# A change to a kernel

A Trainium2 kernel in raw Bass. Each change is traced through the code before it is run; then its result is given, and at the end why.

## The inputs

From the reference program:

~~~python
kernel_name = 'mk_macaron_d1_jaxref_r4_b3d023'
~~~

The reference program's inputs, by name, type and shape:

~~~text
L0_attn_x: float32 [2, 4096, 256]
L0_attn_Wk: float32 [256, 256]
L0_attn_bk: float32 [256]
L0_attn_Wv: float32 [256, 256]
L0_attn_bv: float32 [256]
L0_attn_ln_g: float32 [256]
L0_attn_ln_b: float32 [256]
L0_attn_Wo: float32 [256, 256]
L0_attn_bo: float32 [256]
L0_ffn_W_r: float32 [256, 256]
L0_ffn_W_k: float32 [256, 256]
L0_ffn_W_v: float32 [256, 256]
L0_ffn_mu_r: float32 [256]
L0_ffn_mu_k: float32 [256]
~~~

## The kernel

This version passes the check below. Parts that the changes do not touch are left out, as marked.

~~~python
from contextlib import ExitStack
import concourse.bass as bass
from concourse import mybir
F32 = mybir.dt.float32
F32R = mybir.dt.float32r
BF16 = mybir.dt.bfloat16
I32 = mybir.dt.int32
ALU = mybir.AluOpType
ACT = mybir.ActivationFunctionType
P = 128
LN_EPS = 1e-5
NORM_EPS = 1e-12
STAT = 6
def need(engine, semaphore, count):
    if isinstance(count, int) and count <= 0:
        return
    engine.wait_ge(semaphore, count)
def rounds(engine, n, before, peel, body):
    def has(done, left):
        return lambda b, d: b + d >= -2 * done and b + d < 2 * (left + 1)
    for done in range(before):
        body(done, has(done, peel))
    with engine.Fori(before, n - peel) as j:
        body(j, has(before, peel))
    for left in reversed(range(peel)):
        body(n - 1 - left, has(n, left))
def at(j, b, d):
    return j + (b + d) // 2, (b + d) % 2
def macaron(nc, x, w_kv, w_o, w_r, w_k, w_v, columns, out):
    B, L, D = x.shape
    FC = D // P
    NT = L // P
    Q = D // 4
    CT = 4
    DT = 2
    CW = CT * P
    NJ = NT // CT
    NP = NT // 2
    NS = B * NJ
    MS = B * NP
    assert B == 2 and D == 2 * P and L % CW == 0
    with ExitStack() as ctx:
        def sb(name, shape, dt=F32):
            return ctx.enter_context(nc.sbuf_tensor(name, shape, dt))
        def sem(name):
            return ctx.enter_context(nc.semaphore(name))
# ... lines 47 to 60 left out
        ident = sb("ident", [P, P])
        upto = sb("upto", [P, P])
        after = sb("after", [P, P])
# ... lines 64 to 88 left out
        gate, gated = (gating_buffers[:, i, :].rearrange("p (t n) -> p t n", n=D) for i in range(2))
        n_st = sb("n_st", [P, 2, 4, STAT])
        n_mv = sb("n_mv", [P, 2, 4, 2])
        n_var = sb("n_var", [P, 2, 4])
# ... lines 93 to 97 left out
        m_xnT = sb("m_xnT", [P, FC, 2 * P])
        ksq = sb("ksq", [P, 2, D])
        ksum = sb("ksum", [P, 2, 2 * Q])
        knorm = sb("knorm", [P, 2, Q])
# ... lines 102 to 107 left out
        bound = kact[:, :, :].rearrange("p b (t n) -> p b t n", n=D)
        ret = sb("ret", [P, 2, 2, D])
        normed = sb("normed", [P, 2, D])
        normedT = sb("normedT", [P, FC, 2 * P])
        bank = [ctx.enter_context(nc.psum_tensor(f"bank{i}", [P, 2, 512], F32)) for i in range(4)]
        k_ps, v_ps = bank[1][:, :, :], bank[3][:, :, :]
        transpose_banks, receptance_banks = ([bank[i][:, :, :], bank[2 - i][:, :, :]] for i in (0, 2))
        v_flat = v_ps.rearrange("p h n -> p (h n)")
        v_tok = v_ps.rearrange("p h (t n) -> p (h t) n", n=D)
        t_bank = bank[0][:, 0, :].rearrange("p (f t) -> p f t", f=FC)
        o_bank = bank[0][:, 1, :].rearrange("p (t n) -> p t n", t=2)
        keys = [bank[1][:, b, :].rearrange("p (t n) -> p t n", t=2) for b in range(2)]
        values = [bank[2][:, b, :].rearrange("p (t n) -> p t n", t=2) for b in range(2)]
        memory = [bank[3][:, b, 0:D] for b in range(2)]
        def tiles(tile, n):
            return res[:, bass.ds(tile * D, n * D)].rearrange("p (t n) -> p t n", n=D)
        def rows(dram, b, j, n):
            return dram[b, bass.ds(j * (n * P), n * P), :].rearrange("(t p) n -> p t n", p=P)
        consts_in = sem("consts_in")
        wo_in = sem("wo_in")
        wkv_in = sem("wkv_in")
        consts_pool = sem("consts_pool")
        setup = sem("setup")
        lnb_folded = sem("lnb_folded")
# ... lines 132 to 135 left out
        shift_zeroed = sem("shift_zeroed")
        table_loaded = sem("table_loaded")
        x_in = [sem(f"x_in{b}") for b in range(2)]
        x_out = [sem(f"x_out{b}") for b in range(2)]
        FFN_SEMS = ["st_done", "stats_done", "var_done", "rstd_done", "shift_done", "xn_done", "xn_act_done", "T_done", "carry_done", "xnT_done",
                    "diff_done", "xk_done", "xkhi_done", "xklo_done", "xr_done", "xrhi_done", "xrlo_done", "k_done",
                    "relu_done", "kact_done", "kacthi_done", "kactlo_done", "r_done", "gate_done", "v_done", "gated_done",
                    "res_done"]
        ffn_sems = [{n: sem(f"f{i}_{n}") for n in FFN_SEMS} for i in range(2)]
        MEM_SEMS = ["st_done", "mv_done", "var_done", "std_done", "rstd_done", "scales_done", "xn_done", "T_done", "xnT_done",
                    "res_done", "K_done", "V_done", "ksq_done", "khalf_done", "ksum_done", "knorm_done", "kmax_done",
                    "kinv_done", "khat_done", "normed_done", "nT_done", "normedT_done", "O_done", "x_done"]
        m = {n: sem(f"m_{n}") for n in MEM_SEMS}
        def for_tiles(name):
            return [sem(f"m_{name}{i}_done") for i in range(2)]
        bprod_done, bhalf_done, bound_done = for_tiles("bprod"), for_tiles("bhalf"), for_tiles("bound")
        rprod_done, rhalf_done, ret_done = for_tiles("rprod"), for_tiles("rhalf"), for_tiles("ret")
        upto_done, after_done = for_tiles("upto"), for_tiles("after")
        def capped(count):
            return min(count, MS) if isinstance(count, int) else count
        def x_ready(engine, stage, b, j):
            if stage == 0:
                engine.wait_ge(x_in[b], 16 * (j + 1))
            else:
                engine.wait_ge(m["x_done"], 2 * CT // 2 * j + b + CT // 2 + 1)
        block = ctx.enter_context(nc.Block())
        def additions(engine, operations, done):
            for o, a, b, op in operations:
                last = engine.tensor_tensor(o, a, b, op)
            last.then_inc(done, 1)
        def bind_sum(engine, j, b, i):
            bind_halves(engine, j, b, i)
            bind_total(engine, j, b, i)
# ... lines 169 to 189 left out
        def ret_sum(engine, j, b, i):
            ret_halves(engine, j, b, i)
            ret_total(engine, j, b, i)
# ... lines 193 to 204 left out
        def ret_total(engine, j, b, i):
            s = 2 * j + b
            engine.wait_ge(rhalf_done[i], s + 1)
            need(engine, m["normed_done"], s - 1)
            additions(engine, [(ret[:, b, i, :], rhalf[:, i, 0, :, :].rearrange("p c n -> p (c n)"),
                                rhalf[:, i, 1, :, :].rearrange("p c n -> p (c n)"), ALU.add)], ret_done[i])
        @block.sync
        def _(sp):
            def load_x(b, j):
                sp.dma_start(tiles(b * NT + j * CT, CT), rows(x, b, j, CT)).then_inc(x_in[b], 16)
            load_x(0, 0)
            sp.dma_start(cols[:, :], columns).then_inc(consts_in, 16)
# ... lines 217 to 225 left out
            done = ffn_sems[1]["res_done"]
            with sp.Fori(0, NJ) as j:
                for b in range(2):
                    sp.wait_ge(done, 2 * j + b + 1)
                    sp.dma_start(rows(out, b, j, CT), tiles(b * NT + j * CT, CT)).then_inc(x_out[b], 16)
            for b in range(2):
                sp.wait_ge(x_out[b], 16 * NJ)
        @block.vector
        def _(dve):
            own_steps = 0
            def own(instruction):
                nonlocal own_steps
                own_steps += 1
                instruction.then_inc(setup, 1)
                dve.wait_ge(setup, own_steps)
            def split_weights_high():
                dve.wait_ge(consts_in, 16 * 4)
                own(nc.vector.tensor_scalar(wffn[:, 2, :, :], wffn[:, 2, :, :], 0.5, None, ALU.mult))
                own(nc.vector.tensor_copy(wffn_hi[:, :, :, :], wffn[:, :, :, :]))
            def split_weights_low(first, end):
                nc.vector.tensor_tensor(wffn_lo[:, first:end, :, :], wffn[:, first:end, :, :],
                                        wffn_hi[:, first:end, :, :].bitcast(F32), ALU.subtract).then_inc(weights_ready, 1)
# ... lines 248 to 261 left out
            def ffn(stage):
# ... lines 263 to 265 left out
                def stats(j, b):
                    x_ready(dve, stage, b, j)
                    t = tiles(b * NT + j * CT, CT)
                    for i in range(CT):
                        last = nc.vector.bn_stats(st[:, b, i, :], t[:, i, :])
                    last.then_inc(e["st_done"], 1)
                def aggregate(j, b):
                    for i in range(CT):
                        last = nc.vector.bn_aggr(mv[:, b, i, :], st[:, b, i, :])
                    last.then_inc(e["stats_done"], 1)
                def normalize(j, b):
                    s = 2 * j + b
                    dve.wait_ge(e["rstd_done"], s + 1)
                    need(dve, e["T_done"], s - 1)
                    nc.vector.scalar_tensor_tensor(shift[:, b, DT:], mv[:, b, DT:, 0], -1.0, rstd[:, b, DT:],
                                                   ALU.mult, ALU.mult).then_inc(e["shift_done"], 1)
                    t = tiles(b * NT + j * CT, CT)
                    for i in range(DT):
                        last = nc.vector.tensor_scalar(xn[:, b, i, :], t[:, i, :], mv[:, b, i, 0:1], rstd[:, b, i:i + 1],
                                                       ALU.subtract, ALU.mult)
                    last.then_inc(e["xn_done"], 1)
                def difference(j, b):
                    s = 2 * j + b
                    dve.wait_ge(e["xnT_done"], s + 1)
                    need(dve, e["xr_done"], FC * s)
                    nc.vector.tensor_tensor(diff[:, :, :], xnT[:, b, :, 1:CW + 1], xnT[:, b, :, 0:CW],
                                            ALU.subtract).then_inc(e["diff_done"], 1)
                def mix(j, b, f, dst, mu, read, done):
                    s = 2 * j + b
                    dve.wait_ge(e["diff_done"], s + 1)
                    for semaphore in read:
                        need(dve, e[semaphore], s)
                    nc.vector.scalar_tensor_tensor(dst[:, f, :], diff[:, f, :], mu[:, f:f + 1], xnT[:, b, f, 0:CW],
                                                   ALU.mult, ALU.add).then_inc(e[done], 1)
                def square_low(j, b, o):
                    s = 2 * j + b
                    dve.wait_ge(e["kacthi_done"], 2 * s + o + 1)
                    nc.vector.tensor_tensor(kact_lo[:, o, :], kact[:, o, :], kact_hi[:, o, :].bitcast(F32),
                                            ALU.subtract).then_inc(e["kactlo_done"], 1)
                def gating(j, b):
                    s = 2 * j + b
                    dve.wait_ge(e["gate_done"], s + 1)
                    dve.wait_ge(e["v_done"], s + 1)
                    need(dve, e["res_done"], s)
                    nc.vector.tensor_tensor(gated, v_tok, gate, ALU.mult).then_inc(e["gated_done"], 1)
                def mix_key(j, b, f):
                    mix(j, b, f, xk, muk, ["xkhi_done", "xklo_done"], "xk_done")
                def mix_receptance(j, b, f):
                    mix(j, b, f, xr, mur, ["xrhi_done", "xrlo_done"], "xr_done")
                def own_wait(s):
                    dve.wait_ge(e["st_done"], s + 1)
                    nc.vector.memset(spare[:, :], 0.0)
                def stats_of(j, b):
                    stats(j, b)
                    own_wait(2 * j + b)
                    aggregate(j, b)
                def first_mix(meanwhile):
                    difference(0, 0)
                    mix_key(0, 0, 0)
                    mix_key(0, 0, 1)
                    meanwhile()
                    mix_receptance(0, 0, 0)
                    mix_receptance(0, 0, 1)
                def body(j, has):
                    for b in range(2):
                        nj, nb = at(j, b, 1)
                        mixing = has(b, 1)
                        if has(b, 2):
                            normalize(j + 1, b)
                        if has(b, -1):
                            gating(*at(j, b, -1))
                        if mixing:
                            difference(nj, nb)
                            mix_key(nj, nb, 0)
                            mix_key(nj, nb, 1)
                        square_low(j, b, 0)
                        square_low(j, b, 1)
                        if mixing:
                            mix_receptance(nj, nb, 0)
                            mix_receptance(nj, nb, 1)
                        if has(b, 4):
                            stats_of(j + 2, b)
                def steps():
                    rounds(dve, NJ, 1, 2, body)
                def last_gating():
                    gating(NJ - 1, 1)
                return stats_of, normalize, first_mix, steps, last_gating
            def mem():
                def ln_stats(r, ret_at, res_at):
                    q = (ret_at or res_at)[1]
                    need(dve, m["res_done"], capped(r - 1))
                    need(dve, m["normed_done"], r - 5)
                    if ret_at is not None:
                        pj, pb = ret_at
                        for i in range(2):
                            dve.wait_ge(ret_done[i], r - 3)
                            last = nc.vector.bn_stats(n_st[:, q, i, :], ret[:, pb, i, :])
                    if res_at is not None:
                        jj, bb = res_at
                        t = tiles(bb * NT + jj * 2, 2)
                        for i in range(2):
                            last = nc.vector.bn_stats(n_st[:, q, 2 + i, :], t[:, i, :])
                    last.then_inc(m["st_done"], 1)
                def ln_span(ret_at, res_at):
                    return (ret_at or res_at)[1], (0 if ret_at is not None else 2), (4 if res_at is not None else 2)
                def ln_moments(r, ret_at, res_at):
                    q, lo, hi = ln_span(ret_at, res_at)
                    for i in range(lo, hi):
                        last = nc.vector.bn_aggr(n_mv[:, q, i, :], n_st[:, q, i, :])
                    last.then_inc(m["mv_done"], 1)
                def ln_variance(r, ret_at, res_at):
                    q, lo, hi = ln_span(ret_at, res_at)
                    dve.wait_ge(m["mv_done"], r + 1)
                    pj = ret_at[0] if ret_at is not None else 0
                    nc.vector.tensor_tensor(n_var[:, q, lo:hi], n_mv[:, q, lo:hi, 1],
                                            eps4[:, bass.ds(pj, 1), lo:hi].rearrange("p j i -> p (j i)"), ALU.add).then_inc(m["var_done"], 1)
                def ln_inverse(r, ret_at, res_at):
                    q, lo, hi = ln_span(ret_at, res_at)
                    dve.wait_ge(m["std_done"], r + 1)
                    nc.vector.reciprocal(n_rstd[:, q, lo:hi], n_std[:, q, lo:hi]).then_inc(m["rstd_done"], 1)
                def ln_scales(r, ret_at, res_at):
                    q, lo, hi = ln_span(ret_at, res_at)
                    dve.wait_ge(m["rstd_done"], r + 1)
                    if res_at is not None:
                        nc.vector.tensor_scalar(n_gain[:, q, :], n_rstd[:, q, 2:4], 1.0, None, ALU.add)
                    nc.vector.scalar_tensor_tensor(n_shift[:, q, lo:hi], n_mv[:, q, lo:hi, 0], -1.0, n_rstd[:, q, lo:hi],
                                                   ALU.mult, ALU.mult).then_inc(m["scales_done"], 1)
                def ln_all(r, ret_at, res_at):
                    for step in (ln_moments, ln_variance, ln_inverse, ln_scales):
                        step(r, ret_at, res_at)
                def key_max(j, b):
                    dve.wait_ge(m["knorm_done"], 2 * j + b + 1)
                    nc.vector.tensor_scalar(knorm[:, :, :], knorm[:, :, :], NORM_EPS, None, ALU.max).then_inc(m["kmax_done"], 1)
                def key_inverse(j, b):
                    s = 2 * j + b
                    dve.wait_ge(m["kmax_done"], s + 1)
                    need(dve, m["khat_done"], s)
                    nc.vector.reciprocal(kinv[:, :, :], knorm[:, :, :]).then_inc(m["kinv_done"], 1)
                def key_unit(j, b):
                    s = 2 * j + b
                    dve.wait_ge(m["kinv_done"], s + 1)
                    dve.wait_ge(m["ksq_done"], s + 1)
                    need(dve, rprod_done[1], s - 1)
                    nc.vector.tensor_tensor(khat[:, b, :, :].rearrange("p t (c n) -> p t c n", n=Q),
                                            keys[b].rearrange("p t (c n) -> p t c n", n=Q),
                                            kinv[:, :, :].unsqueeze(2).to_broadcast([P, 2, 4, Q]), ALU.mult).then_inc(m["khat_done"], 1)
                def all_products(dst, b, i, of, done):
                    nc.vector.tensor_tensor(
                        dst[:, i, :, :].rearrange("p (a b) n -> p a b n", a=4),
                        of.rearrange("p (a n) -> p a n", n=Q).unsqueeze(2).to_broadcast([P, 4, 4, Q]),
                        khat[:, b, i, :].rearrange("p (b n) -> p b n", n=Q).unsqueeze(1).to_broadcast([P, 4, 4, Q]),
                        ALU.mult).then_inc(done, 1)
                def bind(j, b, i):
                    s = 2 * j + b
                    dve.wait_ge(m["khat_done"], s + 1)
                    dve.wait_ge(m["V_done"], s + 1)
                    need(dve, bound_done[i], s)
                    all_products(bprod, b, i, values[b][:, i, :], bprod_done[i])
                def retrieve(j, b, i):
                    s = 2 * j + b
                    need(dve, ret_done[i], s)
                    dve.wait_ge(upto_done[i], s + 1)
                    all_products(rprod, b, i, memory[b], rprod_done[i])
                def first_layernorms():
                    dve.wait_ge(ffn_sems[0]["res_done"], B)
                    for r in range(3):
                        where = None, (r // 2, r % 2)
                        ln_stats(r, *where)
                        dve.wait_ge(m["st_done"], r + 1)
                        ln_all(r, *where)
                def first_bind():
                    key_max(0, 0)
                    key_inverse(0, 0)
                    key_unit(0, 0)
                    bind(0, 0, 0)
                    bind(0, 0, 1)
                    key_max(0, 1)
                    key_inverse(0, 1)
                    dve.wait_ge(ffn_sems[0]["res_done"], NS)
                def body(j, has):
                    for b in range(2):
                        s = 2 * j + b
                        if has(b, 1):
                            key_unit(*at(j, b, 1))
                            bind(*at(j, b, 1), 0)
                        retrieve(j, b, 0)
                        where = at(j, b, -1) if has(b, -1) else None, at(j, b, 3) if has(b, 3) else None
                        ln_stats(s + 3, *where)
                        dve.wait_ge(m["st_done"], s + 4)
                        if has(b, 1):
                            bind(*at(j, b, 1), 1)
                        ln_moments(s + 3, *where)
                        ret_halves(nc.vector, j, b, 0)
                        ln_variance(s + 3, *where)
                        ret_total(nc.vector, j, b, 0)
                        ln_inverse(s + 3, *where)
                        retrieve(j, b, 1)
                        ln_scales(s + 3, *where)
                        if has(b, 2):
                            key_max(j + 1, b)
                        if has(b, 2):
                            key_inverse(j + 1, b)
                def steps():
                    rounds(dve, NP, 2, 2, body)
                def last_layernorm():
                    where = (NP - 1, 1), None
                    ln_stats(MS + 3, *where)
                    dve.wait_ge(m["st_done"], MS + 4)
                    ln_all(MS + 3, *where)
                return first_layernorms, first_bind, steps, last_layernorm
            stats_of, normalize, first_mix, ffn_steps, last_gating = ffn(0)
            first_layernorms, first_bind, mem_steps, last_layernorm = mem()
            nc.vector.memset(ones[:, :], 1.0)
            stats_of(0, 0)
            split_weights_high()
            normalize(0, 0)
            split_weights_low(0, 1)
            stats_of(0, 1)
            def before_receptance():
                normalize(0, 1)
                prepare_memory()
# ... lines 487 to 500 left out
            normalize(0, 1)
            first_mix(lambda: None)
            stats_of(1, 0)
            stats_of(1, 1)
# ... lines 505 to 507 left out
        def _(act):
            tables = 0
            def load_table(function):
                nonlocal tables
                need(act, table_loaded, tables)
                nc.scalar.activation(spare_act[:, :], eps_tile[:, 0:1], function).then_inc(table_loaded, 1)
                tables += 1
            def ffn(stage):
# ... lines 516 to 518 left out
                def evict_xT(j, b, first):
                    s = 2 * j + b
                    act.wait_ge(e["T_done"], s + 1)
                    need(act, e["xr_done"], FC * (s - 1))
                    if not first:
                        nc.scalar.copy(xnT[:, b, :, 0:1], xnT[:, b, :, CW:CW + 1]).then_inc(e["carry_done"], 1)
                        act.wait_ge(e["carry_done"], s - 1)
                    nc.scalar.copy(xnT[:, b, :, 1:CW + 1], xT_ps).then_inc(e["xnT_done"], 1)
                def normalize(j, b):
                    s = 2 * j + b
# ... lines 529 to 534 left out
                def key_high(j, b):
                    s = 2 * j + b
                    act.wait_ge(e["xk_done"], FC * (s + 1))
                    need(act, e["k_done"], 2 * s)
                    nc.scalar.copy(xk_hi[:, :, :], xk[:, :, :]).then_inc(e["xkhi_done"], 1)
                def receptance_high(j, b):
                    s = 2 * j + b
                    act.wait_ge(e["xr_done"], FC * (s + 1))
                    need(act, e["r_done"], s)
                    nc.scalar.copy(xr_hi[:, :, :], xr[:, :, :]).then_inc(e["xrhi_done"], 1)
                def relu(j, b, o):
                    s = 2 * j + b
                    act.wait_ge(e["k_done"], 2 * s + o + 1)
                    need(act, e["kactlo_done"], 2 * s)
                    nc.scalar.activation(relu_k[:, o, :], k_ps[:, o, :], ACT.Relu).then_inc(e["relu_done"], 1)
                def square(j, b, o):
                    act.wait_ge(e["relu_done"], 2 * (2 * j + b) + o + 1)
                    nc.scalar.activation(kact[:, o, :], relu_k[:, o, :], ACT.Square).then_inc(e["kact_done"], 1)
                def square_high(j, b, o):
                    s = 2 * j + b
                    act.wait_ge(e["kact_done"], 2 * s + o + 1)
                    need(act, e["v_done"], s)
                    nc.scalar.copy(kact_hi[:, o, :], kact[:, o, :]).then_inc(e["kacthi_done"], 1)
                def key_activation(j, b):
                    relu(j, b, 0)
# ... lines 560 to 564 left out
                def sigmoid(j, b):
                    s = 2 * j + b
                    act.wait_ge(e["r_done"], s + 1)
                    need(act, e["gated_done"], s)
                    nc.scalar.activation(gate, r_tok, ACT.Sigmoid).then_inc(e["gate_done"], 1)
# ... lines 570 to 578 left out
                def body(j, has):
                    for b in range(2):
                        if has(b, 2):
                            normalize(j + 1, b)
                        key_activation(j, b)
                        if has(b, 1):
                            key_high(*at(j, b, 1))
                            receptance_high(*at(j, b, 1))
                        sigmoid(j, b)
                        if has(b, 2):
                            evict_xT(j + 1, b, False)
                def steps():
                    rounds(act, NJ, 1, 2, body)
                return normalize, first_block, steps
            def mem():
                def std(r, q, lo, hi):
                    act.wait_ge(m["var_done"], r + 1)
                    nc.scalar.activation(n_std[:, q, lo:hi], n_var[:, q, lo:hi], ACT.Sqrt).then_inc(m["std_done"], 1)
                def normalize(j, b):
                    s = 2 * j + b
                    act.wait_ge(m["scales_done"], s + 1)
                    need(act, m["T_done"], s)
                    t = tiles(b * NT + j * 2, 2)
                    for i in range(2):
                        last = nc.scalar.activation(m_xn[:, i, :], t[:, i, :], ACT.Identity, bias=n_shift[:, b, 2 + i:3 + i],
                                                    scale=n_rstd[:, b, 2 + i:3 + i])
                    last.then_inc(m["xn_done"], 1)
                def add_normalized(j, b):
                    t = tiles(b * NT + j * 2, 2)
                    for i in range(2):
                        last = nc.scalar.activation(t[:, i, :], t[:, i, :], ACT.Identity, bias=n_shift[:, b, 2 + i:3 + i],
                                                    scale=n_gain[:, b, i:i + 1])
                    last.then_inc(m["res_done"], 1)
                def evict_xT(j, b):
                    s = 2 * j + b
                    act.wait_ge(m["T_done"], s + 1)
                    need(act, m["V_done"], s)
                    nc.scalar.copy(m_xnT[:, :, :], t_bank).then_inc(m["xnT_done"], 1)
                def key_square(j, b):
                    s = 2 * j + b
                    act.wait_ge(m["K_done"], s + 1)
                    need(act, m["ksum_done"], s)
                    nc.scalar.activation(ksq[:, :, :], keys[b], ACT.Square).then_inc(m["ksq_done"], 1)
                def key_norm(j, b):
                    s = 2 * j + b
                    act.wait_ge(m["ksum_done"], s + 1)
                    need(act, m["kinv_done"], s)
                    nc.scalar.activation(knorm[:, :, :], ksum[:, :, 0:Q], ACT.Sqrt).then_inc(m["knorm_done"], 1)
                def ret_normalize(j, b):
                    s = 2 * j + b
                    act.wait_ge(m["scales_done"], s + 5)
                    need(act, m["nT_done"], s)
                    for i in range(2):
                        last = nc.scalar.activation(normed[:, i, :], ret[:, b, i, :], ACT.Identity, bias=n_shift[:, b, i:i + 1],
                                                    scale=n_rstd[:, b, i:i + 1])
                    last.then_inc(m["normed_done"], 1)
                def store_x(j, b):
                    act.wait_ge(m["O_done"], 2 * j + b + 1)
                    nc.scalar.copy(tiles(b * NT + j * 2, 2), o_bank).then_inc(m["x_done"], 1)
                def evict_nT(j, b):
                    s = 2 * j + b
                    act.wait_ge(m["nT_done"], s + 1)
                    need(act, m["O_done"], s)
                    nc.scalar.copy(normedT[:, :, :], t_bank).then_inc(m["normedT_done"], 1)
                def first_keys():
                    load_table(ACT.Sqrt)
                    std(0, 0, 2, 4)
                    normalize(0, 0)
                    evict_xT(0, 0)
                    add_normalized(0, 0)
                    std(1, 1, 2, 4)
                    normalize(0, 1)
                    std(2, 0, 2, 4)
                    key_square(0, 0)
                    evict_xT(0, 1)
                    key_norm(0, 0)
                    add_normalized(0, 1)
                    key_square(0, 1)
                    key_norm(0, 1)
                    normalize(1, 0)
                def body(j, has):
                    for b in range(2):
                        ahead, behind = has(b, 2), has(b, -2)
                        if behind:
                            ret_normalize(j - 1, b)
                        if ahead:
                            evict_xT(j + 1, b)
                        if has(b, -3):
                            store_x(*at(j, b, -3))
                        if ahead:
                            add_normalized(j + 1, b)
                            key_square(j + 1, b)
                        if behind:
                            evict_nT(j - 1, b)
                        std(2 * j + b + 3, 1 - b, 0 if has(b, -1) else 2, 4 if has(b, 3) else 2)
                        if ahead:
                            key_norm(j + 1, b)
                        if has(b, 3):
                            normalize(*at(j, b, 3))
                def steps():
                    rounds(act, NP, 2, 2, body)
                    store_x(NP - 2, 1)
                    ret_normalize(NP - 1, 0)
                    evict_nT(NP - 1, 0)
                    std(MS + 3, 1, 0, 2)
                    ret_normalize(NP - 1, 1)
                    store_x(NP - 1, 0)
                def last_evict():
                    evict_nT(NP - 1, 1)
                def last_store():
                    store_x(NP - 1, 1)
# ... lines 690 to 694 left out
            normalize(0, 0)
            first_block(lambda: None)
            act.wait_ge(bias_rows_ready, 1)
            nc.scalar.copy(bias3[:, :], v_flat[:, 0:3 * D]).then_inc(bias_rows_ready, 1)
            ffn_steps()
            first_keys()
# ... lines 701 to 708 left out
        def _(pool):
            def prepare():
                nc.gpsimd.memset(ident[:, :], 0.0)
                nc.gpsimd.memset(upto[:, :], 1.0)
                nc.gpsimd.memset(after[:, :], 1.0)
# ... lines 714 to 717 left out
                nc.gpsimd.memset(eps_tile[:, :], LN_EPS)
                nc.gpsimd.iota(pos[:, :], pattern=[[P, NT]], base=1, channel_multiplier=1).then_inc(consts_pool, 1)
                pool.wait_ge(consts_pool, 1)
                nc.gpsimd.affine_select(out=ident[:, :], in_=ident[:, :], compare_op=ALU.not_equal, fill=1.0,
# ... lines 722 to 727 left out
            def ffn(stage):
                e = ffn_sems[stage]
                xT_ps = transpose_banks[stage]
                r_tok = receptance_banks[stage].rearrange("p h (t n) -> p (h t) n", n=D)
                def inverse_std(j, b):
                    s = 2 * j + b
                    pool.wait_ge(e["stats_done"], s + 1)
                    nc.gpsimd.tensor_tensor(rstd[:, b, :], mv[:, b, :, 1], eps_tile[:, :], ALU.add).then_inc(e["var_done"], 1)
                    pool.wait_ge(e["var_done"], s + 1)
                    nc.gpsimd.tensor_tensor(rstd[:, b, :], rstd[:, b, :], minus_half[:, :], ALU.pow).then_inc(e["rstd_done"], 1)
                def key_low(j, b):
                    s = 2 * j + b
                    pool.wait_ge(e["xkhi_done"], s + 1)
                    nc.gpsimd.tensor_tensor(xk_lo[:, :, :], xk[:, :, :], xk_hi[:, :, :].bitcast(F32),
                                            ALU.subtract).then_inc(e["xklo_done"], 1)
                def receptance_low(j, b):
                    s = 2 * j + b
                    pool.wait_ge(e["xrhi_done"], s + 1)
                    nc.gpsimd.tensor_tensor(xr_lo[:, :, :], xr[:, :, :], xr_hi[:, :, :].bitcast(F32),
                                            ALU.subtract).then_inc(e["xrlo_done"], 1)
                def residual(j, b):
                    s = 2 * j + b
                    pool.wait_ge(e["gated_done"], s + 1)
                    t = tiles(b * NT + j * CT, CT)
                    nc.gpsimd.tensor_tensor(t, t, gated, ALU.add).then_inc(e["res_done"], 1)
                inverse_std(0, 0)
                inverse_std(0, 1)
                key_low(0, 0)
                receptance_low(0, 0)
                inverse_std(1, 0)
                def body(j, has):
                    for b in range(2):
                        if has(b, 3):
                            inverse_std(*at(j, b, 3))
                        if has(b, -1):
                            residual(*at(j, b, -1))
                        if has(b, 1):
                            key_low(*at(j, b, 1))
                            receptance_low(*at(j, b, 1))
                rounds(pool, NJ, 1, 2, body)
                residual(NJ - 1, 1)
            def mem():
                def key_sum(j, b):
                    s = 2 * j + b
                    pool.wait_ge(m["ksq_done"], s + 1)
                    need(pool, m["knorm_done"], s)
                    nc.gpsimd.tensor_tensor(ksum[:, :, :], ksq[:, :, 0:2 * Q], ksq[:, :, 2 * Q:4 * Q], ALU.add).then_inc(m["khalf_done"], 1)
                    pool.wait_ge(m["khalf_done"], s + 1)
                    nc.gpsimd.tensor_tensor(ksum[:, :, 0:Q], ksum[:, :, 0:Q], ksum[:, :, Q:2 * Q], ALU.add).then_inc(m["ksum_done"], 1)
                pool.wait_ge(ffn_sems[0]["xr_done"], FC * NS)
                nc.gpsimd.memset(xnT[:, :, :, 0:1], 0.0).then_inc(shift_zeroed, 1)
                key_sum(0, 0)
                bind_sum(nc.gpsimd, 0, 0, 0)
                key_sum(0, 1)
                bind_sum(nc.gpsimd, 0, 0, 1)
                def body(j, has):
                    for b in range(2):
                        if has(b, -1):
                            ret_sum(nc.gpsimd, *at(j, b, -1), 1)
                        if has(b, 1):
                            bind_sum(nc.gpsimd, *at(j, b, 1), 0)
                        if has(b, 2):
                            key_sum(j + 1, b)
                        if has(b, 1):
                            bind_sum(nc.gpsimd, *at(j, b, 1), 1)
                rounds(pool, NP, 2, 2, body)
                ret_sum(nc.gpsimd, NP - 1, 1, 1)
# ... lines 795 to 798 left out
        def _(pe):
# ... lines 800 to 807 left out
            def bias_rows():
                pe.wait_ge(bias_lines_ready, 1)
                for c in range(3 * FC):
                    last = nc.tensor.transpose(v_flat[:, c * P:(c + 1) * P], bias_lines[:, c, :], ident[:, :])
                last.then_inc(bias_rows_ready, 1)
# ... lines 813 to 820 left out
            def ffn(stage):
                e = ffn_sems[stage]
                xT_ps = transpose_banks[stage]
                r_tok = receptance_banks[stage].rearrange("p h (t n) -> p (h t) n", n=D)
                def transposes(j, b):
                    s = 2 * j + b
                    pe.wait_ge(e["xn_done"], s + 1)
                    pe.wait_ge(e["xn_act_done"], s + 1)
                    need(pe, e["xnT_done"], s)
                    for f in range(FC):
                        for i in range(CT):
                            last = nc.tensor.transpose(xT_ps[:, f, i * P:(i + 1) * P], xn[:, b, i, f * P:(f + 1) * P], ident[:, :])
                    last.then_inc(e["T_done"], 1)
                def key(j, b):
                    s = 2 * j + b
                    pe.wait_ge(e["xklo_done"], s + 1)
                    need(pe, e["relu_done"], 2 * s)
                    for o in range(FC):
                        parts(k_ps[:, o, :],
                              lambda f: wffn_hi[:, 0, f, o * P:(o + 1) * P], lambda f: wffn_lo[:, 0, f, o * P:(o + 1) * P],
                              lambda f: xk_hi[:, f, :], lambda f: xk_lo[:, f, :]).then_inc(e["k_done"], 1)
                def by_token(dst, x_hi, x_lo, w):
                    for i in range(CT):
                        last = parts(dst[:, i, :],
                                     lambda f: x_hi[:, f, i * P:(i + 1) * P], lambda f: x_lo[:, f, i * P:(i + 1) * P],
                                     lambda f: wffn_hi[:, w, f, :], lambda f: wffn_lo[:, w, f, :])
                    return last
                def receptance(j, b):
                    s = 2 * j + b
                    pe.wait_ge(e["xrlo_done"], s + 1)
                    need(pe, e["gate_done"], s)
                    by_token(r_tok, xr_hi, xr_lo, 1).then_inc(e["r_done"], 1)
                def value(j, b):
                    s = 2 * j + b
                    pe.wait_ge(e["kactlo_done"], 2 * s + 2)
                    need(pe, e["gated_done"], s)
                    by_token(v_tok, kact_hi, kact_lo, 2).then_inc(e["v_done"], 1)
                def body(j, has):
                    for b in range(2):
                        first = not has(b, -1)
                        key(j, b)
                        if stage == 0 and first:
                            pe.wait_ge(weights_ready, 2)
                        if stage == 1 and first:
                            pe.wait_ge(m["x_done"], MS)
                        receptance(j, b)
                        if has(b, 2):
                            transposes(j + 1, b)
                        if stage == 0 and first:
                            pe.wait_ge(bias_rows_ready, 2)
                        value(j, b)
                def steps():
                    rounds(pe, NJ, 1, 2, body)
                return transposes, steps
            def mem(ffn_transposes):
                def transposes(j, b):
                    s = 2 * j + b
                    pe.wait_ge(m["xn_done"], s + 1)
                    need(pe, m["xnT_done"], s)
                    need(pe, m["normedT_done"], s - 4)
                    for f in range(FC):
                        for i in range(2):
                            last = nc.tensor.transpose(t_bank[:, f, i * P:(i + 1) * P], m_xn[:, i, f * P:(f + 1) * P], ident[:, :])
                    last.then_inc(m["T_done"], 1)
                def project(dst, col, done):
                    for i in range(2):
                        for f in range(FC):
                            nc.tensor.matmul(dst[:, i, :], m_xnT[:, f, i * P:(i + 1) * P], wkv[:, f, col:col + D],
                                             start=f == 0, stop=False)
                        last = nc.tensor.matmul(dst[:, i, :], ones[:, :], bias3[:, col:col + D], start=False, stop=True)
                    last.then_inc(done, 1)
                def project_keys(j, b):
                    s = 2 * j + b
                    pe.wait_ge(m["xnT_done"], s + 1)
                    need(pe, m["khat_done"], s - 1)
                    project(keys[b], 0, m["K_done"])
                def project_values(j, b):
                    s = 2 * j + b
                    need(pe, bprod_done[1], s - 1)
                    project(values[b], D, m["V_done"])
                def sum_upto(j, b, i):
                    s = 2 * j + b
                    pe.wait_ge(bound_done[i], s + 1)
                    nc.tensor.matmul(memory[b], upto[:, :], bound[:, b, i, :], start=False, stop=True,
                                     skip_group_check=True).then_inc(upto_done[i], 1)
                def sum_after(j, b, i):
                    s = 2 * j + b
                    pe.wait_ge(rprod_done[i], s + 1)
                    nc.tensor.matmul(memory[b], after[:, :], bound[:, b, i, :], start=False, stop=True,
                                     skip_group_check=True).then_inc(after_done[i], 1)
                def ret_transposes(j, b):
                    s = 2 * j + b
                    pe.wait_ge(m["normed_done"], s + 1)
                    pe.wait_ge(m["xnT_done"], capped(s + 5))
                    for f in range(FC):
                        for i in range(2):
                            last = nc.tensor.transpose(t_bank[:, f, i * P:(i + 1) * P], normed[:, i, f * P:(f + 1) * P], ident[:, :])
                    last.then_inc(m["nT_done"], 1)
                def output(j, b):
                    s = 2 * j + b
                    pe.wait_ge(m["normedT_done"], s + 1)
                    pe.wait_ge(m["res_done"], s + 1)
                    t = tiles(b * NT + j * 2, 2)
                    need(pe, m["x_done"], s)
                    for i in range(2):
                        for f in range(FC):
                            nc.tensor.matmul(o_bank[:, i, :], normedT[:, f, i * P:(i + 1) * P], wo[:, f, :],
                                             start=f == 0, stop=False)
                        nc.tensor.matmul(o_bank[:, i, :], ones[:, :], bias3[:, 2 * D:], start=False, stop=False)
                        last = nc.tensor.matmul(o_bank[:, i, :], ident[:, :], t[:, i, :], start=False, stop=True)
                    last.then_inc(m["O_done"], 1)
                pe.wait_ge(wkv_in, 16)
# ... lines 933 to 941 left out
                for b in range(2):
                    nc.tensor.matmul(memory[b], upto[:, :], zeros[:, :], start=True, stop=True, skip_group_check=True)
                def body(j, has):
                    for b in range(2):
                        sum_upto(j, b, 0)
                        if has(b, -1):
                            sum_after(*at(j, b, -1), 1)
                        if has(b, 2):
                            transposes(j + 1, b)
                            project_keys(j + 1, b)
                        sum_after(j, b, 0)
                        sum_upto(j, b, 1)
                        if has(b, 2):
                            project_values(j + 1, b)
                        if has(b, -2):
                            ret_transposes(j - 1, b)
                            output(j - 1, b)
                rounds(pe, NP, 2, 2, body)
                ret_transposes(NP - 1, 0)
                output(NP - 1, 0)
                ret_transposes(NP - 1, 1)
                ffn_transposes(0, 0)
                output(NP - 1, 1)
                ffn_transposes(0, 1)
            transposes, ffn_steps = ffn(0)
# ... lines 967 to 976 left out
POOL_CONSTS = 2
def kernel(L0_attn_x, L0_attn_Wk, L0_attn_bk, L0_attn_Wv, L0_attn_bv, L0_attn_ln_g, L0_attn_ln_b, L0_attn_Wo, L0_attn_bo,
# ... lines 979 to 982 left out
    def by_component(a):
        a = np.asarray(a)
        return a.reshape(a.shape[0] // 4, 4, -1).transpose(1, 0, 2).reshape(a.shape)
# ... lines 986 to 999 left out
    args = [nc.dram_tensor(name, a.shape, mybir.dt.from_np(a.dtype), kind="ExternalInput").ap() for name, a in arrays.items()]
    out = nc.dram_tensor("out", arrays["x"].shape, F32, kind="ExternalOutput").ap()
# ... lines 1002 to 1005 left out
~~~

## The check

Each version is built for the chip and then run in the instruction-level simulator with its race detector on. The run must end, and the outputs must be finite and agree with the reference within bounds. A version can fail by a data race, a semaphore race, a deadlock, NaN or inf, wrong values, a read of memory that it has not written, or a refusal by the build. The simulator fills memory that was never written with NaN and refuses most reads of bytes that still belong to an earlier tile.

## Change 1, to the kernel above

~~~diff
--- before.py
+++ after.py
@@ -119,6 +119,7 @@
         keys = [bank[1][:, b, :].rearrange("p (t n) -> p t n", t=2) for b in range(2)]
         values = [bank[2][:, b, :].rearrange("p (t n) -> p t n", t=2) for b in range(2)]
         memory = [bank[3][:, b, 0:D] for b in range(2)]
+        rt_bank = bank[3][:, :, D:2 * D]
         def tiles(tile, n):
             return res[:, bass.ds(tile * D, n * D)].rearrange("p (t n) -> p t n", n=D)
         def rows(dram, b, j, n):
@@ -142,7 +143,7 @@
                     "relu_done", "kact_done", "kacthi_done", "kactlo_done", "r_done", "gate_done", "v_done", "gated_done",
                     "res_done"]
         ffn_sems = [{n: sem(f"f{i}_{n}") for n in FFN_SEMS} for i in range(2)]
-        MEM_SEMS = ["st_done", "mv_done", "var_done", "std_done", "rstd_done", "scales_done", "xn_done", "T_done", "xnT_done",
+        MEM_SEMS = ["st_done", "st_ret_done", "mv_done", "var_done", "std_done", "rstd_done", "scales_done", "xn_done", "T_done", "xnT_done",
                     "res_done", "K_done", "V_done", "ksq_done", "khalf_done", "ksum_done", "knorm_done", "kmax_done",
                     "kinv_done", "khat_done", "normed_done", "nT_done", "normedT_done", "O_done", "x_done"]
         m = {n: sem(f"m_{n}") for n in MEM_SEMS}
@@ -351,21 +352,26 @@
                     gating(NJ - 1, 1)
                 return stats_of, normalize, first_mix, steps, last_gating
             def mem():
-                def ln_stats(r, ret_at, res_at):
-                    q = (ret_at or res_at)[1]
-                    need(dve, m["res_done"], capped(r - 1))
-                    need(dve, m["normed_done"], r - 5)
+                def ln_stats_res(r, ret_at, res_at):
+                    if res_at is not None:
+                        jj, q = res_at
+                        need(dve, m["res_done"], capped(r - 1))
+                        t = tiles(q * NT + jj * 2, 2)
+                        for i in range(2):
+                            nc.vector.bn_stats(n_st[:, q, 2 + i, :], t[:, i, :]).then_inc(m["st_done"], 1)
+                def ln_stats_ret(r, ret_at, res_at):
                     if ret_at is not None:
-                        pj, pb = ret_at
+                        need(dve, m["res_done"], capped(r - 1))
+                        need(dve, m["normed_done"], r - 5)
+                        pj, q = ret_at
                         for i in range(2):
                             dve.wait_ge(ret_done[i], r - 3)
-                            last = nc.vector.bn_stats(n_st[:, q, i, :], ret[:, pb, i, :])
+                            nc.vector.bn_stats(n_st[:, q, i, :], ret[:, q, i, :]).then_inc(m["st_ret_done"], 1)
+                def own_stats(r, ret_at, res_at):
                     if res_at is not None:
-                        jj, bb = res_at
-                        t = tiles(bb * NT + jj * 2, 2)
-                        for i in range(2):
-                            last = nc.vector.bn_stats(n_st[:, q, 2 + i, :], t[:, i, :])
-                    last.then_inc(m["st_done"], 1)
+                        dve.wait_ge(m["st_done"], 2 * (r + 1))
+                    if ret_at is not None:
+                        dve.wait_ge(m["st_ret_done"], 2 * (r - 3))
                 def ln_span(ret_at, res_at):
                     return (ret_at or res_at)[1], (0 if ret_at is not None else 2), (4 if res_at is not None else 2)
                 def ln_moments(r, ret_at, res_at):
@@ -430,8 +436,8 @@
                     dve.wait_ge(ffn_sems[0]["res_done"], B)
                     for r in range(3):
                         where = None, (r // 2, r % 2)
-                        ln_stats(r, *where)
-                        dve.wait_ge(m["st_done"], r + 1)
+                        ln_stats_res(r, *where)
+                        own_stats(r, *where)
                         ln_all(r, *where)
                 def first_bind():
                     key_max(0, 0)
@@ -445,13 +451,15 @@
                 def body(j, has):
                     for b in range(2):
                         s = 2 * j + b
+                        where = at(j, b, -1) if has(b, -1) else None, at(j, b, 3) if has(b, 3) else None
                         if has(b, 1):
                             key_unit(*at(j, b, 1))
+                        ln_stats_res(s + 3, *where)
+                        if has(b, 1):
                             bind(*at(j, b, 1), 0)
                         retrieve(j, b, 0)
-                        where = at(j, b, -1) if has(b, -1) else None, at(j, b, 3) if has(b, 3) else None
-                        ln_stats(s + 3, *where)
-                        dve.wait_ge(m["st_done"], s + 4)
+                        ln_stats_ret(s + 3, *where)
+                        own_stats(s + 3, *where)
                         if has(b, 1):
                             bind(*at(j, b, 1), 1)
                         ln_moments(s + 3, *where)
@@ -469,8 +477,8 @@
                     rounds(dve, NP, 2, 2, body)
                 def last_layernorm():
                     where = (NP - 1, 1), None
-                    ln_stats(MS + 3, *where)
-                    dve.wait_ge(m["st_done"], MS + 4)
+                    ln_stats_ret(MS + 3, *where)
+                    own_stats(MS + 3, *where)
                     ln_all(MS + 3, *where)
                 return first_layernorms, first_bind, steps, last_layernorm
             stats_of, normalize, first_mix, ffn_steps, last_gating = ffn(0)
@@ -639,7 +647,7 @@
                     s = 2 * j + b
                     act.wait_ge(m["nT_done"], s + 1)
                     need(act, m["O_done"], s)
-                    nc.scalar.copy(normedT[:, :, :], t_bank).then_inc(m["normedT_done"], 1)
+                    nc.scalar.copy(normedT[:, :, :], rt_bank).then_inc(m["normedT_done"], 1)
                 def first_keys():
                     load_table(ACT.Sqrt)
                     std(0, 0, 2, 4)
@@ -663,13 +671,13 @@
                             ret_normalize(j - 1, b)
                         if ahead:
                             evict_xT(j + 1, b)
+                        if behind:
+                            evict_nT(j - 1, b)
                         if has(b, -3):
                             store_x(*at(j, b, -3))
                         if ahead:
                             add_normalized(j + 1, b)
                             key_square(j + 1, b)
-                        if behind:
-                            evict_nT(j - 1, b)
                         std(2 * j + b + 3, 1 - b, 0 if has(b, -1) else 2, 4 if has(b, 3) else 2)
                         if ahead:
                             key_norm(j + 1, b)
@@ -877,7 +885,6 @@
                     s = 2 * j + b
                     pe.wait_ge(m["xn_done"], s + 1)
                     need(pe, m["xnT_done"], s)
-                    need(pe, m["normedT_done"], s - 4)
                     for f in range(FC):
                         for i in range(2):
                             last = nc.tensor.transpose(t_bank[:, f, i * P:(i + 1) * P], m_xn[:, i, f * P:(f + 1) * P], ident[:, :])
@@ -911,10 +918,10 @@
                 def ret_transposes(j, b):
                     s = 2 * j + b
                     pe.wait_ge(m["normed_done"], s + 1)
-                    pe.wait_ge(m["xnT_done"], capped(s + 5))
+                    need(pe, m["normedT_done"], s)
                     for f in range(FC):
                         for i in range(2):
-                            last = nc.tensor.transpose(t_bank[:, f, i * P:(i + 1) * P], normed[:, i, f * P:(f + 1) * P], ident[:, :])
+                            last = nc.tensor.transpose(rt_bank[:, f, i * P:(i + 1) * P], normed[:, i, f * P:(f + 1) * P], ident[:, :])
                     last.then_inc(m["nT_done"], 1)
                 def output(j, b):
                     s = 2 * j + b
@@ -948,13 +955,15 @@
                             sum_after(*at(j, b, -1), 1)
                         if has(b, 2):
                             transposes(j + 1, b)
+                        if has(b, -2):
+                            ret_transposes(j - 1, b)
+                        if has(b, 2):
                             project_keys(j + 1, b)
                         sum_after(j, b, 0)
                         sum_upto(j, b, 1)
                         if has(b, 2):
                             project_values(j + 1, b)
                         if has(b, -2):
-                            ret_transposes(j - 1, b)
                             output(j - 1, b)
                 rounds(pe, NP, 2, 2, body)
                 ret_transposes(NP - 1, 0)
~~~

### Trace

1. Hunks in order.
 - `rt_bank = bank[3][:, :, D:2 * D]` is added, with shape [128, 2, 256].
 - `st_ret_done` is added to `MEM_SEMS`.
 - `ln_stats` is split into `ln_stats_res` (`st_done`, 2 increments), `ln_stats_ret` (`st_ret_done`, 2 increments) and `own_stats` (waits).
 - `first_layernorms`, DVE `body` and `last_layernorm` call the new functions; the residual statistics move before `bind(.., 0)`.
 - ACT `evict_nT` reads `rt_bank`, and it moves before `store_x` and `add_normalized`.
 - PE `transposes` loses its wait on `normedT_done`.
 - PE `ret_transposes` writes `rt_bank`; its `xnT_done` wait becomes `need(pe, m["normedT_done"], s)`.
 - PE `body` issues `ret_transposes` before `project_keys`.

2. Shapes and banks. `bank[3]` is [128, 2, 512] fp32, so each half is 512*4 = 2048 bytes, one PSUM bank. `memory[b]` is columns 0-255 of half b, and `rt_bank[:, f]` is columns 256-511 of half f. The columns are disjoint, but both halves now hold two users. Each transpose writes 128 columns inside one bank. `normedT` [128, 2, 256] matches `rt_bank`. PE writes and ACT reads of PSUM are legal.

3. Statistics counts. Rounds r=0,1,2 have a residual part and each adds 2, so `st_done` is 2, 4, 6 against `2 * (r + 1)` = 2, 4, 6. At s=0, r=3, the value is 8 against 8. The first ret part is s=1, r=4: `st_ret_done` reaches 2 against `2 * (4 - 3)` = 2. The last, r=MS+3, needs 2*MS after MS ret parts. The last residual part is r=MS-1, needing 2*MS. Both sequences meet their waits exactly, each with one producer engine.

4. Can `ln_stats_res` overwrite statistics still being read? Round r writes `n_st[:, q, 2:4]`, last read by `ln_moments` of round r-2. That round's `ln_variance` waits for `mv_done` on DVE. This closes. For the tile, `res_done >= capped(r - 1)` still precedes the residual read; the tile of item r was made by stage 0, and `first_bind` waits `res_done` = NS. The ret read has `ret_done[i] >= r - 3`.

5. Does the earlier `res_done` wait hang? DVE body s waits for `res_done >= s+2`, item s+1, which ACT adds in body s-1. Before that ACT now runs `evict_nT` of item s-3, needing `nT_done >= s-2` and `O_done >= s-3`. PE body s-1 issues that transpose after `sum_upto(s-1,0)` and `sum_after(s-2,1)`; these need the bind issued in DVE body s-2 and the retrieve of DVE body s-2. `normed_done` of item s-3 needs `scales_done >= s+2`, round s+1, DVE body s-2. `O_done` of item s-4 comes at the end of PE body s-2, and its `x_done` and `normedT_done` come from ACT body s-2. Nothing needs DVE body s. No cycle appears in the printed lines.

6. Removed PE waits. `t_bank` no longer receives `normed`, so `m["xnT_done"] >= s` covers its only reader. `rt_bank` has one reader, `evict_nT`, and `need(pe, m["normedT_done"], s)` covers the rewrite for s>=1. For s=0 no earlier use of `rt_bank` remains in the memory phase; stage 0's last read of `bank[3]` is guarded, if at all, in left-out lines before the zero matmuls. In stage 1 `value` follows `pe.wait_ge(m["x_done"], MS)`, after the last `evict_nT`.

7. Is `bank[3]` used by two engines at once? Take j=1, b=0, s=2, the first trip with `has(b, -2)`. PE runs `sum_upto(1, 0, 0)`, raising `upto_done[0]` to 3. DVE's `retrieve(1, 0, 0)` waits `upto_done[0] >= 3` and reads `memory[0]`, half 0 columns 0-255. PE goes on to `sum_after(0, 1, 1)`, `transposes(2, 0)` and `ret_transposes(0, 0)`. The last waits only for `normed_done >= 1`; its other wait is skipped at s=0. It writes both halves, half 0 included. Nothing makes it wait for `rprod_done[0] >= 3`; that wait stands later, in `sum_after(1, 0, 0)`. `normed_done >= 1` depends on `scales_done >= 5`, from DVE body s=1, before this retrieve. So the DVE read and PE write in bank half 0 × all four quadrants are unordered.

8. The other direction: after `nT_done` = 1, ACT reads both halves in `evict_nT(0, 0)`. PE continues through `project_keys` to `sum_after(1, 0, 0)`, which waits for `rprod_done[0]`, a DVE event, and writes half 0. `normedT_done` is not waited for until `output`. ACT and DVE may also read half 0 together. A middle trip is the same: `need(normedT_done, s)` orders only the previous eviction. The Trainium skill's PSUM page says any two engines on one bank × quadrant collide even at disjoint columns, reads included, and asks for guarding by bank. Disjoint columns therefore do not close this. The other memory-phase buffers printed are kept bank by bank: `t_bank` and `o_bank` in different halves, and `keys`, `values`, `memory` one bank per b.

9. Written-bits. `memory[b]` gets `start=True` once, with `zeros`; all later sums use `start=False`. PE transposes carry no printed flag. Repeated fp32 transposes into `t_bank` must replace, not add, which fits each beginning its own group. The skill's PSUM page states that a `first_mm` write clears the bits of the whole 2 KiB bank in its quadrants. `ret_transposes(0, 0)` would then clear the bits of both `memory` columns, and `sum_after(1, 0, 0)` would overwrite the running prefix. In the passing code `t_bank` lies in `bank[0]`, away from `memory`. This is a second fault, giving finite wrong values, subject to the unprinted default flag.

10. Weighing. Semaphore counts, slots and progress close. Two faults come from placing `rt_bank` beside `memory`. The unordered bank use between DVE's `retrieve` and PE's `ret_transposes` arises at j=1 during the run, while lost accumulation shows only when outputs are compared. The forecast is a PSUM bank conflict reported as a data race; were only bytes compared, wrong values would follow instead.

Verdict before the run: it fails with a data race (chance of passing: 4 in 100).

### Result

The version failed with a data race.

~~~text
PsumBankConflict: PSUM bank conflict (core 0): DVE READ(bank3) and the earlier PE WRITE(bank3) both use PSUM bank 6, partitions 0-31, and nothing orders them: the earlier instruction is PE instruction #1179 and engine DVE is only synchronized with PE instructions through #1172.
Prior Instruction I-4203 :  PE Matmult out=[dt.float32@bank3_set+384:[[1024, 128], [1, 128]]] in=[dt.float32@ident_set:[[128, 128], [1, 128]], dt.float32@normed_set+256:[[512, 128], [1, 128]]] start_tensor_calc=True stop_tensor_calc=True is_transpose=True tile_size=(128, 128) tile_position=(0, 0) 
Current Instruction I-803 : DVE TensorTensor wait:S[m_upto0_done]>=3 out=[dt.float32@gating_buffers_set:[[2048, 128], [1, 1024]]] in=[dt.float32@bank3_set:[[1024, 128], [64, 4], [0, 4], [1, 64]], dt.float32@khat_set:[[1024, 128], [0, 4], [1, 256]]] op=AluOpType.mult  update:S[m_rprod0_done]++1
~~~

## Trying a fix

Step 7 found it: DVE I-803 is `retrieve(1, 0, 0)` with `m_upto0_done>=3`; PE I-4203, #1179, is `ret_transposes(0, 0)` writing `bank3_set+384`, PSUM bank 6. DVE is synchronized only through #1172. `rt_bank` must leave `memory`'s banks; `o_bank`, used only by PE and ACT, can be guarded.

~~~diff
--- before.py
+++ after.py
@@ -120,5 +120,5 @@
         values = [bank[2][:, b, :].rearrange("p (t n) -> p t n", t=2) for b in range(2)]
         memory = [bank[3][:, b, 0:D] for b in range(2)]
-        rt_bank = bank[3][:, :, D:2 * D]
+        rt_bank = bank[0][:, 1, :].rearrange("p (f t) -> p f t", f=FC)
         def tiles(tile, n):
             return res[:, bass.ds(tile * D, n * D)].rearrange("p (t n) -> p t n", n=D)
@@ -672,8 +672,8 @@
                         if ahead:
                             evict_xT(j + 1, b)
+                        if has(b, -3):
+                            store_x(*at(j, b, -3))
                         if behind:
                             evict_nT(j - 1, b)
-                        if has(b, -3):
-                            store_x(*at(j, b, -3))
                         if ahead:
                             add_normalized(j + 1, b)
@@ -919,5 +919,5 @@
                     s = 2 * j + b
                     pe.wait_ge(m["normed_done"], s + 1)
-                    need(pe, m["normedT_done"], s)
+                    need(pe, m["x_done"], s)
                     for f in range(FC):
                         for i in range(2):
~~~

Item s now alternates strictly in bank[0] half 1: `x_done >= s`, transposes, `evict_nT`, `normedT_done >= s + 1`, `output`, `store_x`. `memory` keeps its banks and written-bits alone. The new wait could deadlock, but `store_x` of the preceding item now precedes `evict_nT`, and its `O_done` comes from the previous PE body. The ACT tail already has this order. Left-out tail lines and the untested statistics split remain modest risks. Chance of passing: 89 in 100.

The patched version passed the check.

The run confirms that with these edits the check reports no conflict and the run ends with values within bounds; the patched version was not run on a chip. The patch cures the fault. It gives up two things: `evict_nT` no longer precedes `store_x`, and `ret_transposes` can no longer overlap the ACT store of the preceding item, since it now writes `o_bank`'s bank. No run tested a hunk alone.

## Why change 1 failed

The deciding rule is in the message and the Trainium skill's PSUM page: two engines on one bank and quadrant must be ordered, even at disjoint columns. Before the change, `ret_transposes` wrote `t_bank`, in a bank without `memory`, guarded by `xnT_done` and `normedT_done`. Only `memory` used its banks in this phase, where `upto_done` and `rprod_done` order PE and DVE.

The kernel could go wrong on a chip: the page reports PSUM_COLLISION, with wrong read data, when such accesses coincide.

The trace in hindsight. Steps 7 and 9 hold. Step 7 decided the case, with the exact trip. Step 9 left the transpose flag open; the message prints `start_tensor_calc=True`, which supports its second fault, though the wrong values themselves were not run. The patched version lacks this fault too: `rt_bank` shares its bank with `o_bank`, whose accumulation starts only after `normedT_done` and is closed and stored before the next transposes. Step 8's pairings of ACT with PE and with DVE are not named by the message and were not run. Step 6 is wrong to leave the handover of `bank[3]` from stage 0 to `rt_bank` to omitted lines. `ret_transposes(0, 0)` waits for `normed_done >= 1`, which needs `scales_done >= 5`; DVE reaches that round only after `first_bind` has waited for stage 0's `res_done` of NS, which follows the last gating. The guard of the zero matmuls stays in omitted lines.

To carry over. When a PSUM buffer is moved into unused columns, list every engine using that 2 KiB bank in the same quadrants and find what orders each cross-engine pair. Also check whether the newcomer's start flag clears the written-bits of an accumulation still open there.
